# A change to a kernel

A Trainium2 kernel in Tile. Each change is traced through the code before it is run; then its result is given, and at the end why.

## The kernel

This version passes the check below.

~~~python
from contextlib import ExitStack
import concourse.bass as bass
import concourse.tile as tile
from concourse import mybir, bass_isa
from concourse.bass import ds
from concourse.ap import dram_disjoint_views
from concourse.masks import make_identity, make_upper_triangular
from concourse._compat import with_exitstack
F32 = mybir.dt.float32
BF16 = mybir.dt.bfloat16
I32 = mybir.dt.int32
U32 = mybir.dt.uint32
I16 = mybir.dt.int16
AF = mybir.ActivationFunctionType
ALU = mybir.AluOpType
AX = mybir.AxisListType
P = 128
QMAX = 127.0
MAGIC = 12582912.0
LN_EPS = 1e-5
@with_exitstack
def adaln_ffn_kernel(
    ctx: ExitStack,
    tc: tile.TileContext,
    xT: bass.AP,
    langs: bass.AP,
    small: bass.AP,
    w_gate: bass.AP,
    w_up: bass.AP,
    w_down: bass.AP,
    w_gate_T: bass.AP,
    w_up_T: bass.AP,
    w_down_T: bass.AP,
    W1: bass.AP,
    b1: bass.AP,
    W2: bass.AP,
    b2: bass.AP,
    gamma: bass.AP,
    beta: bass.AP,
    Wr: bass.AP,
    Wx: bass.AP,
    out: bass.AP,
):
    nc = tc.nc
    B, _, KC, S = xT.shape
    T = B * S
    NL1, D, A = W1.shape
    E = Wr.shape[1]
    I = w_gate_T.shape[1] // KC
    LR = (small.shape[1] - 2 * D - 2) // KC
    R = 16
    NL0 = LR // R
    NJ = S // P
    NT = T // P
    NM = (I + P - 1) // P
    rows = [min(P, I - m * P) for m in range(NM)]
    assert D == KC * P and S == 512 and LR <= P and rows[-1] % 32 == 0 and A % 32 == 0 and A < P
    const = ctx.enter_context(tc.tile_pool(name="const", bufs=1))
    dram = ctx.enter_context(tc.tile_pool(name="dram", bufs=1, space=bass.MemoryType.DRAM))
    psum = None
    def bank(name):
        return psum.tile([P, 512], F32, tag="ps", name=name)
    ident = const.tile([P, P], F32, name="ident")
    make_identity(nc, ident)
    pcol = const.tile([P, 1], F32, name="pcol")
    nc.gpsimd.iota(pcol, pattern=[[0, 1]], base=0, channel_multiplier=1, allow_small_or_imprecise_dtypes=True)
    def act_scale(top, sig, name):
        scale = const.tile([P, 1], F32, name=f"{name}_scale")
        nc.vector.tensor_scalar(scale, sig, top, 1.0 / QMAX, ALU.mult, ALU.mult)
        inv = const.tile([P, 1], F32, name=f"{name}_inv")
        nc.vector.reciprocal(inv, scale)
        return scale, inv
    ROW = D + 4
    CAP = T + P
    lists = dram.tile([E * CAP + P, ROW], F32, name="lists")
    own_rows = dram_disjoint_views(lists, 2 * NT)
    rt = ctx.enter_context(tc.tile_pool(name="rt", bufs=1))
    pad = rt.tile([P, ROW], F32, name="pad")
    nc.vector.memset(pad, 0.0)
    nc.gpsimd.iota(pad[:, D : D + 1].bitcast(I32), pattern=[[0, 1]], base=T, channel_multiplier=1)
    upper = rt.tile([P, P], BF16, name="upper")
    make_upper_triangular(nc, upper, diag=False)
    ones = rt.tile([P, P], BF16, name="ones")
    nc.vector.memset(ones, 1.0)
    iot = rt.tile([P, NJ, E], F32, name="iot")
    nc.gpsimd.iota(iot, pattern=[[0, NJ], [1, E]], base=0, channel_multiplier=0, allow_small_or_imprecise_dtypes=True)
    start = rt.tile([P, NJ, E], F32, name="start")
    nc.gpsimd.iota(
        start, pattern=[[0, NJ], [CAP, E]], base=0, channel_multiplier=0, allow_small_or_imprecise_dtypes=True
    )
    half = rt.tile([P, NJ], F32, name="half")
    nc.vector.memset(half, -0.5)
    sofar = rt.tile([P, E], BF16, name="sofar")
    nc.vector.memset(sofar, 0.0)
    full = NM - 1
    last = rows[-1]
    assert 2 * last == P and KC == 2
    with tc.tile_pool(name="l0", bufs=1) as l0, tc.tile_pool(name="vp", bufs=2) as vp, tc.tile_pool(
        name="adw", bufs=2
    ) as adw:
        wgT = l0.tile([P, KC, I], BF16, name="wgT")
        wuT = l0.tile([P, KC, I], BF16, name="wuT")
        wdT = l0.tile([P, NM, D], BF16, name="wdT")
        swg = l0.tile([P, NM], F32, name="swg")
        swu = l0.tile([P, NM], F32, name="swu")
        swd = l0.tile([P, KC], F32, name="swd")
        x_sb = l0.tile([P, B, KC, S], F32, name="x_sb")
        yq = l0.tile([P, B, KC, S], BF16, name="yq")
        HB = B // 2
        PAIR = (2 * full + 1) * S
        lower = l0.tile([P, HB // 2 * PAIR], F32, name="lower")
        upper_ = l0.tile([P, HB // 2 * PAIR], F32, name="upper_")
        NY = 2 * KC * S
        spots = [lower[:, HB // 2 * PAIR - (3 - k) * NY :][:, :NY] for k in range(3)]
        spots.append(upper_[:, HB // 2 * PAIR - NY :])
        y_pairs = [sp.rearrange("p (z c t) -> p z c t", z=2, c=KC) for sp in spots]
        hmax = l0.tile([P, HB, NM], F32, name="hmax")
        def h_pair(k):
            return (lower if k < HB // 2 else upper_)[:, k % 2 * PAIR : (k % 2 + 1) * PAIR]
        def h_full(k):
            return h_pair(k)[:, : 2 * full * S].rearrange("p (m z t) -> p m z t", z=2, t=S)
        def h_last(k):
            return h_pair(k)[:, 2 * full * S :]
        def rounded(dst, src, inv):
            v = vp.tile([P, 3 * S], I16, tag="v", name="v")
            shape = list(src.shape)[1:]
            n = shape[0] if len(shape) == 1 else shape[0] * shape[1]
            v = v[:, :n] if len(shape) == 1 else v[:, :n].rearrange("p (a b) -> p a b", b=shape[1])
            nc.scalar.activation(v, src, AF.Copy, scale=inv)
            return lambda: nc.vector.tensor_scalar(dst, v, QMAX, -QMAX - 1.0, ALU.min, ALU.max)
        batches = [dict() for _ in range(B)]
        langs_sb = l0.tile([P, HB + 2 * B], I32, name="langs_sb")
        wr = l0.tile([P, KC, E], F32, name="wr")
        def fetch_adapter(b):
            st = batches[b]
            l = nc.sync.value_load(langs_sb[0:1, HB + B + b : HB + B + b + 1], min_val=0, max_val=NL1 - 1)
            st["w1"] = w1 = adw.tile([P, KC, A], F32, name="w1")
            nc.sync.dma_start(w1, W1[ds(l, 1)].rearrange("o (c p) a -> p (o c) a", p=P))
            st["w2"] = w2 = adw.tile([A + 1, D], F32, name="w2")
            nc.sync.dma_start(w2[:A], W2[ds(l, 1)].rearrange("o a h -> (o a) h"))
            nc.sync.dma_start(w2[A : A + 1], b2[ds(l, 1)])
            st["b1c"] = b1c = adw.tile([A, 1], F32, name="b1c")
            nc.sync.dma_start(b1c, b1[ds(l, 1)].rearrange("o a -> a o"))
            st["gam"] = gam = adw.tile([P, D], F32, name="gam")
            nc.sync.dma_start(gam, gamma[ds(l, 1)].rearrange("o d -> (o d)").partition_broadcast(P))
            st["bet"] = bet = adw.tile([P, D], F32, name="bet")
            nc.sync.dma_start(bet, beta[ds(l, 1)].rearrange("o d -> (o d)").partition_broadcast(P))
        with tc.tile_pool(name="hw", bufs=1) as hw, tc.tile_pool(
            name="wide", bufs=4, space=bass.MemoryType.PSUM
        ) as wide, tc.manual_schedule():
            def banks(name):
                return wide.tile([P, 2 * S], F32, tag="pw", name=name)
            HR = P // 2
            assert LR == HR
            nc.scalar.dma_start(langs_sb, langs)
            small_sb = hw.tile([P, KC * LR + D + 2 + D], F32, name="small_sb")
            nc.sync.dma_start(small_sb, small)
            aT = small_sb[:, : KC * LR].rearrange("p (c r) -> p c r", r=LR)
            bT = small_sb[:, KC * LR :][:, :D]
            clips = small_sb[:, KC * LR + D :][:, :2]
            emb_sb = small_sb[:NL0, KC * LR + D + 2 :]
            taken = 0
            def piece(w, a, b):
                nonlocal taken
                raw = upper_[:, taken : taken + a * b]
                taken += a * b
                nc.sync.dma_start(raw, w)
                return raw.rearrange("p (a b) -> p a b", b=b)
            for b in range(4):
                nc.sync.dma_start(x_sb[:, b], xT[b])
            raw_g = piece(w_gate, NM, D)
            for b in range(4, B):
                nc.sync.dma_start(x_sb[:, b], xT[b])
            raw_u = piece(w_up, NM, D)
            raw_gT = piece(w_gate_T, KC, I)
            raw_uT = piece(w_up_T, KC, I)
            raw_d = piece(w_down, KC, I)
            raw_dT = piece(w_down_T, NM, D)
            assert taken <= HB // 2 * PAIR - NY
            nc.sync.dma_start(wr, Wr.rearrange("(c p) e -> p c e", p=P))
            nc.sync.dma_start(lists[E * CAP :], pad)
            sig = hw.tile([P, 2], F32, name="sig")
            nc.scalar.activation(sig, clips, AF.Sigmoid)
            warm = hw.tile([P, 2], F32, name="warm")
            nc.scalar.activation(warm, sig, AF.Silu)
            idf = hw.tile([P, HB + B], F32, name="idf")
            nc.vector.tensor_copy(idf, langs_sb[:, : HB + B])
            prow = hw.tile([P, 1], F32, name="prow")
            nc.vector.tensor_copy(prow[:HR], pcol[:HR])
            nc.vector.tensor_scalar(prow[HR:], pcol[HR:], float(HR), None, ALU.subtract)
            off = hw.tile([P, HB], F32, name="off")
            nc.vector.tensor_scalar(off, idf[:, :HB], float(R), prow, ALU.mult, ALU.subtract)
            low = hw.tile([P, HB], F32, name="low")
            nc.vector.tensor_scalar(low, off, 0.0, None, ALU.is_le)
            mask = hw.tile([P, HB], F32, name="mask")
            nc.vector.scalar_tensor_tensor(mask, off, -float(R), low, ALU.is_gt, ALU.mult)
            hot = hw.tile([NL0, B], F32, name="hot")
            nc.vector.tensor_scalar(hot, idf[:NL0, HB:], pcol[:NL0], None, ALU.is_equal)
            emb = hw.tile([P, KC, B], F32, name="emb")
            pe = banks("pe")
            for c in range(KC):
                nc.tensor.matmul(
                    pe[:, c * B : (c + 1) * B], lhsT=emb_sb[:, c * P : (c + 1) * P], rhs=hot, start=True, stop=True
                )
            nc.vector.tensor_copy(emb.rearrange("p c b -> p (c b)"), pe[:, : KC * B])
            ymax = hw.tile([P, HB], F32, name="ymax")
            def abs_max(dst, src):
                nc.vector.tensor_reduce(dst, src, AX.X, ALU.max, apply_absolute_value=True)
            def lora_in(k):
                pr = banks("pr")
                for c in range(KC):
                    for z in range(2):
                        nc.tensor.matmul(
                            pr[z * HR : (z + 1) * HR, :S],
                            lhsT=aT[:, c],
                            rhs=x_sb[:, 2 * k + z, c],
                            start=c == 0,
                            stop=c == KC - 1,
                        )
                t = hw.tile([P, S], F32, tag="t", bufs=2, name="t")
                nc.scalar.activation(t, pr[:, :S], AF.Copy, scale=mask[:, k : k + 1])
                return t
            def lora_out(k, t):
                for c in range(KC):
                    py = banks("py")
                    for z in range(2):
                        zs = slice(z * HR, (z + 1) * HR)
                        nc.tensor.matmul(
                            py[:, z * S : (z + 1) * S], lhsT=bT[zs, c * P : (c + 1) * P], rhs=t[zs], start=True, stop=True
                        )
                    for z in range(2):
                        b = 2 * k + z
                        nc.scalar.activation(
                            y_pairs[k][:, z, c], py[:, z * S : (z + 1) * S], AF.Identity, bias=emb[:, c, b : b + 1]
                        )
            def row_scales(name, raw, scale):
                top = hw.tile(list(scale.shape), F32, name=f"top_{name}")
                abs_max(top, raw)
                nc.vector.tensor_scalar(scale, top, 1.0 / QMAX, None, ALU.mult)
                inv = hw.tile(list(scale.shape), F32, name=f"inv_{name}")
                nc.vector.reciprocal(inv, scale)
                return inv
            def across(pi, at, col, n):
                nc.tensor.transpose(pi[:, at : at + n], col.to_broadcast([n, P]), ident[:n, :n])
            def spread(inv):
                pi = banks("pi")
                for m in range(NM):
                    across(pi, m * P, inv[: rows[m], m : m + 1], rows[m])
                return pi
            def weight_in(name, raw_T, pi):
                wq = hw.tile([P, KC, I], I16, tag="wq", bufs=2, name=f"wq_{name}")
                nc.vector.tensor_tensor(wq, raw_T, pi[:, :I].unsqueeze(1).to_broadcast([P, KC, I]), ALU.mult)
                return wq.rearrange("p c i -> p (c i)")
            def abs_max_all(dst, stats, name):
                own = hw.tile([P, 1], F32, name=name)
                nc.vector.tensor_reduce(own, stats, AX.X, ALU.max)
                pi = banks("pi")
                across(pi, 0, own, P)
                nc.vector.tensor_reduce(dst, pi[:, :P], AX.X, ALU.max)
            ts = {0: lora_in(0)}
            for k in range(HB):
                if k + 1 < HB:
                    ts[k + 1] = lora_in(k + 1)
                if k == 0:
                    inv_g = row_scales("g", raw_g, swg)
                elif k == 3:
                    inv_u = row_scales("u", raw_u, swu)
                    pi_g = spread(inv_g)
                    wq_g = weight_in("g", raw_gT, pi_g)
                lora_out(k, ts.pop(k))
                abs_max(ymax[:, k : k + 1], y_pairs[k].rearrange("p z c t -> p (z c t)"))
            nc.scalar.copy(wgT.rearrange("p c i -> p (c i)"), wq_g)
            ytop = hw.tile([P, 1], F32, name="ytop")
            abs_max_all(ytop, ymax, "ytop_own")
            pi_u = spread(inv_u)
            sx, rx = act_scale(ytop, sig[:, 0:1], "x")
            def round_y(b):
                return rounded(
                    yq[:, b].rearrange("p c t -> p (c t)"), y_pairs[b // 2][:, b % 2].rearrange("p c t -> p (c t)"), rx
                )
            for w_scale in (swg, swu):
                nc.vector.tensor_scalar(w_scale, w_scale, sx, None, ALU.mult)
            first = round_y(0)
            second = round_y(1)
            wq_u = weight_in("u", raw_uT, pi_u)
            first()
            nc.vector.tensor_copy(wuT.rearrange("p c i -> p (c i)"), wq_u)
            second()
            def gate_chunk(k, m, by_pool):
                ms = slice(m * P, (m + 1) * P)
                h = h_full(k)[:, m].rearrange("p z t -> p (z t)")
                pg, pu = banks("pg"), banks("pu")
                for p, w in ((pg, wgT), (pu, wuT)):
                    for c in range(KC):
                        for z in range(2):
                            nc.tensor.matmul(
                                p[:, z * S : (z + 1) * S],
                                lhsT=w[:, c, ms],
                                rhs=yq[:, 2 * k + z, c],
                                start=c == 0,
                                stop=c == KC - 1,
                            )
                finish(h, pg, pu, m, by_pool)
            def finish(h, pg, pu, m, by_pool):
                n = h.shape[1]
                g = hw.tile([P, 2 * S], F32, bufs=3, tag="g", name="g")[:, :n]
                nc.scalar.activation(g, pg[:, :n], AF.Silu, scale=swg[:, m : m + 1])
                if by_pool:
                    u = hw.tile([P, 2 * S], F32, bufs=2, tag="u", name="u")
                    nc.scalar.activation(u, pu[:, :n], AF.Copy, scale=swu[:, m : m + 1])
                    nc.gpsimd.tensor_tensor(h, u, g, ALU.mult)
                else:
                    nc.vector.scalar_tensor_tensor(h, pu[:, :n], swu[:, m : m + 1], g, ALU.mult, ALU.mult)
            def last_chunk(k):
                pg, pu = banks("pg"), banks("pu")
                for p, w in ((pg, wgT), (pu, wuT)):
                    for c in range(KC):
                        for z in range(2):
                            nc.tensor.matmul(
                                p[z * last : (z + 1) * last, :S],
                                lhsT=w[:, c, full * P :],
                                rhs=yq[:, 2 * k + z, c],
                                start=c == 0,
                                stop=c == KC - 1,
                            )
                finish(h_last(k), pg, pu, full, False)
            def chunk_max(k, m):
                src = h_last(k) if m == full else h_full(k)[:, m].rearrange("p z t -> p (z t)")
                abs_max(hmax[:, k, m : m + 1], src)
            for k in range(HB):
                later = [b for b in (2 * k + 2, 2 * k + 3) if b < B]
                gate_chunk(k, 0, True)
                gate_chunk(k, 1, False)
                gate_chunk(k, 2, True)
                seconds = [round_y(b) for b in later]
                chunk_max(k, 0)
                chunk_max(k, 1)
                for second in seconds:
                    second()
                gate_chunk(k, 4, True)
                gate_chunk(k, 3, False)
                chunk_max(k, 2)
                last_chunk(k)
                chunk_max(k, 3)
                chunk_max(k, full)
                chunk_max(k, 4)
                if k == 0:
                    inv_d = row_scales("d", raw_d, swd)
                    fetch_adapter(0)
                    fetch_adapter(1)
                elif k == 1:
                    pi = banks("pi")
                    for c in range(KC):
                        across(pi, c * P, inv_d[:, c : c + 1], P)
                    wq_d = hw.tile([P, NM, D], I16, tag="wqd", name="wq_d")
                    nc.vector.tensor_tensor(wq_d, raw_dT, pi[:, :D].unsqueeze(1).to_broadcast([P, NM, D]), ALU.mult)
                    nc.vector.tensor_copy(wdT.rearrange("p m h -> p (m h)"), wq_d.rearrange("p m h -> p (m h)"))
            htop = l0.tile([P, 1], F32, name="htop")
            abs_max_all(htop, hmax.rearrange("p b k -> p (b k)"), "htop_own")
            sh, rh = act_scale(htop, sig[:, 1:2], "h")
            nc.vector.tensor_scalar(swd, swd, sh, None, ALU.mult)
        psum = ctx.enter_context(tc.tile_pool(name="psum", bufs=8, space=bass.MemoryType.PSUM))
        with tc.tile_pool(name="ad", bufs=2) as ad:
            ha_sb = [ad.tile([A + 1, S], F32, bufs=1, name=f"ha{k}") for k in range(2)]
            for ha in ha_sb:
                nc.gpsimd.memset(ha[A : A + 1], 1.0)
            flat = yq.rearrange("p b c t -> p (b c t)")
            hq_sb = [
                flat[:, k * full * S : (k + 1) * full * S].rearrange("p (m t) -> p m t", t=S) for k in range(2)
            ]
            hl_sb = [flat[:, (2 * full + k) * S : (2 * full + k + 1) * S] for k in range(2)]
            def quantise(b):
                batches[b]["hq"] = hq = hq_sb[b % 2]
                batches[b]["x"] = x_sb[:, b]
                h = h_full(b // 2)[:, :, b % 2]
                for m0, m1 in ((0, 1), (1, 3), (3, 5)) if b == 0 else ((0, 3), (3, 5)):
                    rounded(hq[:, m0:m1], h[:, m0:m1], rh)()
                if b % 2 == 0:
                    rounded(hl_sb[b // 2 % 2], h_last(b // 2), rh)()
            def down_and_add(b):
                hq, xb = batches[b].pop("hq"), batches[b]["x"]
                zs = slice(b % 2 * last, (b % 2 + 1) * last)
                for c in range(KC):
                    pd = bank("pd")
                    cs = slice(c * P, (c + 1) * P)
                    for m in range(full):
                        nc.tensor.matmul(pd, lhsT=wdT[:, m, cs], rhs=hq[:, m], start=m == 0, stop=False)
                    nc.tensor.matmul(pd, lhsT=wdT[zs, full, cs], rhs=hl_sb[b // 2 % 2][zs], start=False, stop=True)
                    nc.vector.scalar_tensor_tensor(xb[:, c], pd, swd[:, c : c + 1], xb[:, c], ALU.mult, ALU.add)
            def adapter_in(b):
                st = batches[b]
                ph = bank("ph")
                for c in range(KC):
                    nc.tensor.matmul(
                        ph[:A], lhsT=st["w1"][:, c], rhs=st["x"][:, c], start=c == 0, stop=c == KC - 1
                    )
                st["ha"] = ha = ha_sb[b % 2]
                nc.scalar.activation(ha[:A], ph[:A], AF.Relu, bias=st["b1c"])
            def turn_x(b):
                batches[b]["xtok"] = xtok = ad.tile([P, NJ, D], F32, name="xtok")
                for j in range(0, NJ, 2):
                    pt = bank("pt2")
                    for k in range(2):
                        for c in range(KC):
                            nc.tensor.transpose(
                                pt[:, k * D + c * P : k * D + (c + 1) * P],
                                batches[b]["x"][:, c, (j + k) * P : (j + k + 1) * P],
                                ident,
                            )
                    nc.scalar.copy(xtok[:, j : j + 2].rearrange("p t d -> p (t d)"), pt)
                nc.sync.dma_start(out[b * S : (b + 1) * S].rearrange("(j p) d -> p j d", p=P), xtok)
            def adapter_out_and_moments(b):
                st = batches[b]
                st["row"] = row = ad.tile([P, NJ, ROW], F32, bufs=3, name="row")
                mv = ad.tile([P, NJ, 2], F32, name="mv")
                for j in range(0, NJ, 2):
                    pz = bank("pz")
                    for k in range(2):
                        nc.tensor.matmul(
                            pz[:, k * D : (k + 1) * D],
                            lhsT=st["ha"][:, (j + k) * P : (j + k + 1) * P],
                            rhs=st["w2"],
                            start=True,
                            stop=True,
                        )
                    nc.vector.tensor_tensor(
                        row[:, j : j + 2, :D], pz.rearrange("p (k d) -> p k d", d=D), st["xtok"][:, j : j + 2], ALU.add
                    )
                    for k in range(2):
                        sq = ad.tile([P, 6], F32, bufs=4, name="sq")
                        nc.vector.bn_stats(sq, row[:, j + k, :D])
                        nc.vector.bn_aggr(mv[:, j + k], sq)
                va = ad.tile([P, NJ], F32, name="va")
                nc.vector.tensor_scalar(va, mv[:, :, 1], LN_EPS, None, ALU.add)
                r0 = ad.tile([P, NJ], F32, name="r0")
                nc.gpsimd.tensor_tensor(r0, va, half, ALU.pow)
                for j in range(NJ):
                    z = row[:, j, :D]
                    nc.vector.scalar_tensor_tensor(z, z, mv[:, j, 0:1], st["gam"], ALU.subtract, ALU.mult)
                st["va"], st["r0"] = va, r0
            def norm(b):
                st = batches[b]
                row, va, r0 = st["row"], st["va"], st["r0"]
                q = ad.tile([P, NJ], F32, name="q")
                nc.vector.tensor_tensor(q, r0, r0, ALU.mult)
                nc.vector.tensor_tensor(q, q, va, ALU.mult)
                nc.vector.tensor_scalar(q, q, -0.5, 1.5, ALU.mult, ALU.add)
                rstd = ad.tile([P, NJ], F32, name="rstd")
                nc.vector.tensor_tensor(rstd, r0, q, ALU.mult)
                for j in range(NJ):
                    z = row[:, j, :D]
                    nc.vector.scalar_tensor_tensor(z, z, rstd[:, j : j + 1], st["bet"], ALU.mult, ALU.add)
            def turn_z(b):
                st = batches[b]
                st["zT"] = zT = ad.tile([P, KC, S], F32, name="zT")
                for c in range(KC):
                    pt = bank("pt3")
                    for j in range(NJ):
                        nc.tensor.transpose(
                            pt[:, j * P : (j + 1) * P], st["row"][:, j, c * P : (c + 1) * P], ident
                        )
                    nc.scalar.copy(zT[:, c], pt)
            def choose(b):
                st = batches[b]
                pl = bank("pl")
                for j in range(NJ):
                    for c in range(KC):
                        nc.tensor.matmul(
                            pl[:, j * E : (j + 1) * E],
                            lhsT=st["zT"][:, c, j * P : (j + 1) * P],
                            rhs=wr[:, c],
                            start=c == 0,
                            stop=c == KC - 1,
                        )
                lg = ad.tile([P, NJ, E], F32, name="lg")
                nc.vector.tensor_copy(lg.rearrange("p t e -> p (t e)"), pl[:, : NJ * E])
                top = ad.tile([P, NJ, 8], F32, name="top")
                idx = ad.tile([P, NJ, 8], U32, name="idx")
                for j in range(NJ):
                    nc.vector.max(top[:, j], lg[:, j])
                    nc.vector.max_index(idx[:, j], top[:, j], lg[:, j])
                idxf = ad.tile([P, NJ, 2], F32, name="idxf")
                nc.vector.tensor_copy(idxf, idx[:, :, 0:2])
                st["hot"] = hot = [ad.tile([P, NJ, E], F32, name=f"hot{k}") for k in range(2)]
                for k in range(2):
                    nc.vector.tensor_tensor(
                        hot[k], iot, idxf[:, :, k : k + 1].to_broadcast([P, NJ, E]), ALU.is_equal
                    )
                st["both"] = both = ad.tile([P, NJ, E], BF16, name="both")
                nc.vector.tensor_tensor(both, hot[0], hot[1], ALU.add)
                gap = ad.tile([P, NJ], F32, name="gap")
                nc.vector.tensor_tensor(gap, top[:, :, 0], top[:, :, 1], ALU.subtract)
                th = ad.tile([P, NJ], F32, name="th")
                nc.scalar.activation(th, gap, AF.Tanh, scale=0.5)
                row = st["row"]
                nc.gpsimd.iota(
                    row[:, :, D : D + 1].bitcast(I32), pattern=[[P, NJ]], base=b * S, channel_multiplier=1
                )
                nc.vector.tensor_scalar(row[:, :, D + 1], th, 0.5, 0.5, ALU.mult, ALU.add)
                nc.vector.tensor_scalar(row[:, :, D + 2], th, -0.5, 0.5, ALU.mult, ALU.add)
                nc.vector.tensor_copy(row[:, :, D + 3], idxf[:, :, 0])
            def hand_out(b):
                st = batches[b]
                both, hot = st["both"], st["hot"]
                pr = bank("prank")
                rank = pr[:, : NJ * E]
                nc.tensor.matmul(rank, lhsT=upper, rhs=both.rearrange("p t e -> p (t e)"), start=True, stop=False)
                for j in range(NJ):
                    rj = pr[:, j * E : (j + 1) * E]
                    for i in range(j):
                        nc.tensor.matmul(rj, lhsT=ones, rhs=both[:, i], start=False, stop=False)
                    nc.tensor.matmul(rj, lhsT=ones, rhs=sofar, start=False, stop=j == NJ - 1)
                grown = ad.tile([P, E], BF16, name="grown")
                with nc.allow_low_precision(reason="counts of at most 32"):
                    nc.vector.tensor_reduce(grown, both.rearrange("p t e -> p e t"), AX.X, ALU.add)
                    nc.vector.tensor_tensor(sofar, sofar, grown, ALU.add)
                place = ad.tile([P, NJ, E], F32, name="place")
                nc.vector.tensor_tensor(
                    place.rearrange("p t e -> p (t e)"), rank, start.rearrange("p t e -> p (t e)"), ALU.add
                )
                slot = ad.tile([P, NJ, 2], F32, name="slot")
                for k in range(2):
                    nc.vector.tensor_tensor(hot[k], hot[k], place, ALU.mult)
                    nc.vector.tensor_reduce(slot[:, :, k], hot[k], AX.X, ALU.add)
                sloti = ad.tile([P, NJ, 2], I32, bufs=3, name="sloti")
                nc.vector.tensor_copy(sloti, slot)
                for j in range(NJ):
                    for k in range(2):
                        nc.gpsimd.indirect_dma_start(
                            out=own_rows[(b * NJ + j) * 2 + k],
                            out_offset=bass.IndirectOffsetOnAxis(ap=sloti[:, j, k : k + 1], axis=0),
                            in_=st["row"][:, j],
                            in_offset=None,
                        )
            with tc.manual_schedule(engines={mybir.EngineType.SP, mybir.EngineType.PE}):
                quantise(0)
                for i in range(B + 3):
                    if 1 <= i <= B:
                        adapter_in(i - 1)
                    if 3 <= i:
                        hand_out(i - 3)
                    if 1 <= i <= B:
                        turn_x(i - 1)
                    if i + 1 < B:
                        quantise(i + 1)
                    if i < B:
                        down_and_add(i)
                    if 2 <= i < B + 2:
                        turn_z(i - 2)
                    if 1 <= i <= B:
                        adapter_out_and_moments(i - 1)
                    if 1 <= i and i + 1 < B:
                        fetch_adapter(i + 1)
                    if 2 <= i < B + 2:
                        choose(i - 2)
                    if 1 <= i <= B:
                        norm(i - 1)
    NBLK = 2 * T // P + E - 1
    pn = bank("pn")
    nc.tensor.matmul(pn[:E, 0:1], lhsT=sofar, rhs=ones[:, 0:1], start=True, stop=True)
    nc.tensor.matmul(pn[0:1, E : 2 * E], lhsT=ones[:, 0:1], rhs=sofar, start=True, stop=True)
    ends = rt.tile([1, E], F32, name="ends")
    nc.vector.tensor_tensor(ends, pn[0:1, E : 2 * E], start[0:1, 0], ALU.add)
    endi = rt.tile([1, E], I32, name="endi")
    nc.vector.tensor_copy(endi, ends)
    for e in range(E):
        r = nc.sync.value_load(endi[0:1, e : e + 1], min_val=e * CAP, max_val=e * CAP + T)
        nc.sync.dma_start(lists[ds(r, P)], pad)
    nb = rt.tile([E, 1], F32, name="nb")
    nc.vector.tensor_scalar(nb, pn[:E, 0:1], 1.0 / P, (P - 1) / (2.0 * P), ALU.mult, ALU.add)
    nc.vector.tensor_scalar(nb, nb, MAGIC, -MAGIC, ALU.add, ALU.add)
    tri = rt.tile([E, E], F32, name="tri")
    make_upper_triangular(nc, tri)
    onesf = rt.tile([E, P], F32, name="onesf")
    nc.vector.memset(onesf, 1.0)
    pc = bank("pc")
    nc.tensor.matmul(pc[:E, 0:1], lhsT=tri, rhs=nb, start=True, stop=True)
    cum = rt.tile([E, 1], F32, name="cum")
    nc.vector.tensor_copy(cum, pc[:E, 0:1])
    NW = 3
    RUN = NBLK // NW
    assert NBLK == NW * RUN
    number = rt.tile([P, NBLK], F32, name="number")
    nc.gpsimd.iota(
        number.rearrange("p (k s) -> p k s", s=NW),
        pattern=[[1, RUN], [RUN, NW]],
        base=0,
        channel_multiplier=0,
        allow_small_or_imprecise_dtypes=True,
    )
    after = rt.tile([E, NBLK], F32, name="after")
    nc.vector.tensor_scalar(after, number[:E], cum, None, ALU.is_ge)
    before_ = rt.tile([E, NBLK], F32, name="before_")
    nc.vector.tensor_scalar(before_, after, nb, None, ALU.mult)
    pe_ = bank("pe_")
    nc.tensor.matmul(pe_[:, :NBLK], lhsT=onesf, rhs=after, start=True, stop=True)
    nc.tensor.matmul(pe_[0:1, P : P + NBLK], lhsT=onesf[:, 0:1], rhs=before_, start=True, stop=True)
    expert = rt.tile([P, NBLK], F32, name="expert")
    nc.vector.tensor_copy(expert, pe_[:, :NBLK])
    first = rt.tile([1, NBLK], F32, name="first")
    nc.vector.tensor_tensor(first, number[0:1], pe_[0:1, P : P + NBLK], ALU.subtract)
    nc.vector.tensor_scalar(first, first, float(P), None, ALU.mult)
    nc.vector.scalar_tensor_tensor(first, expert[0:1], float(CAP), first, ALU.mult, ALU.add)
    nc.vector.tensor_scalar(first, first, float(E * CAP), None, ALU.min)
    wexp = rt.tile([1, NBLK], F32, name="wexp")
    nc.vector.tensor_scalar(wexp, expert[0:1], float(E - 1), None, ALU.min)
    fresh = rt.tile([1, NBLK], F32, name="fresh")
    nc.vector.memset(fresh, 1.0)
    nc.vector.tensor_tensor(fresh[:, NW:], wexp[:, NW:], wexp[:, :-NW], ALU.not_equal)
    steer = rt.tile([1, NBLK, 3], I32, name="steer")
    nc.vector.tensor_copy(steer[:, :, 0], first)
    nc.vector.tensor_scalar(steer[:, :, 1], wexp, float(P), None, ALU.mult)
    nc.vector.tensor_copy(steer[:, :, 2], fresh)
    GU = 2 * I
    AHEAD = 4
    NH = 3
    wsb = ctx.enter_context(tc.tile_pool(name="wsb", bufs=1))
    gu_sb = [wsb.tile([P, KC, GU], F32, name=f"gu{s}") for s in range(NW)]
    dn_sb = [wsb.tile([P, NM, D], F32, name=f"dn{s}") for s in range(NW)]
    hid_sb = [wsb.tile([P, NM, P], F32, name=f"hid{s}") for s in range(NH)]
    for hid in hid_sb:
        nc.gpsimd.memset(hid[:last, full], 0.0)
    mo = ctx.enter_context(tc.tile_pool(name="mo", bufs=3))
    steps = {}
    def fetch_rows(i):
        r = nc.sync.value_load(steer[0:1, i, 0:1], min_val=0, max_val=E * CAP)
        xb = mo.tile([P, ROW], F32, bufs=AHEAD + 4, name="xb")
        nc.sync.dma_start(xb, lists[ds(r, P)])
        steps[i] = dict(xb=xb)
    def fetch_gate_up(i):
        st = steps[i]
        st["w"] = nc.sync.value_load(steer[0:1, i, 1:2], min_val=0, max_val=(E - 1) * P)
        st["f"] = nc.sync.value_load(steer[0:1, i, 2:3], min_val=0, max_val=1)
        st["gu"] = gu_sb[i % NW]
        nc.sync.dma_start(
            st["gu"].rearrange("p c n -> p (c n)"),
            Wx[ds(st["w"], P), : KC * GU],
            cond=st["f"] > 0,
            bounds_check="skip_entire_dma",
        )
    def fetch_down(i):
        st = steps[i]
        st["dn"] = dn_sb[i % NW]
        nc.sync.dma_start(
            st["dn"].rearrange("p m d -> p (m d)"),
            Wx[ds(st["w"], P), KC * GU :],
            cond=st["f"] > 0,
            bounds_check="skip_entire_dma",
        )
    def turn(i):
        st = steps[i]
        xb = st["xb"]
        pt = bank("pt4")
        for c in range(KC):
            nc.tensor.transpose(pt[:, c * P : (c + 1) * P], xb[:, c * P : (c + 1) * P], ident)
        xbT = mo.tile([P, KC, P], F32, name="xbT")
        nc.scalar.copy(xbT.rearrange("p c t -> p (c t)"), pt[:, :D])
        st["xbT"] = xbT
        m0 = mo.tile([P, 1], F32, name="m0")
        nc.vector.tensor_scalar(m0, xb[:, D + 3 : D + 4], expert[:, i : i + 1], None, ALU.is_equal)
        dw = mo.tile([P, 1], F32, name="dw")
        nc.vector.tensor_tensor(dw, xb[:, D + 1 : D + 2], xb[:, D + 2 : D + 3], ALU.subtract)
        wt = mo.tile([P, 1], F32, name="wt")
        nc.vector.scalar_tensor_tensor(wt, dw, m0, xb[:, D + 2 : D + 3], ALU.mult, ALU.add)
        st["wt"] = wt
    def gate_up(i):
        st = steps[i]
        gu, xbT = st["gu"], st["xbT"]
        pa, pb, pd = bank("pga"), bank("pgb"), bank("pgc")
        spots = [(pa, m * P) for m in range(4)] + [(pb, m * P) for m in range(4)] + [(pd, 0), (pd, P), (pd, 2 * P)]
        hid = hid_sb[i % NH]
        g = mo.tile([P, NM, P], F32, name="g")
        for n, (bk, at) in enumerate(spots):
            for c in range(KC):
                nc.tensor.matmul(
                    bk[:, at : at + P], lhsT=gu[:, c, n * P : (n + 1) * P], rhs=xbT[:, c], start=c == 0, stop=c == KC - 1
                )
        nc.scalar.activation(g[:, :4].rearrange("p m t -> p (m t)"), pa, AF.Silu)
        nc.vector.tensor_tensor(
            hid[:, :4].rearrange("p m t -> p (m t)"), pb, g[:, :4].rearrange("p m t -> p (m t)"), ALU.mult
        )
        nc.scalar.activation(g[:, 4], pd[:, :P], AF.Silu)
        nc.vector.tensor_tensor(hid[:, 4], pd[:, P : 2 * P], g[:, 4], ALU.mult)
        nc.scalar.activation(g[last : 2 * last, 5], pd[:last, 2 * P : 3 * P], AF.Silu)
        nc.vector.tensor_tensor(
            hid[last : 2 * last, 5], pd[last : 2 * last, 2 * P : 3 * P], g[last : 2 * last, 5], ALU.mult
        )
        st["hid"] = hid
    def down(i):
        st = steps.pop(i)
        hid, dn = st["hid"], st["dn"]
        po = bank("po")
        for m in range(NM):
            nc.tensor.matmul(po[:, :D], lhsT=hid[:, m], rhs=dn[:, m], start=m == 0, stop=m == NM - 1)
        y = mo.tile([P, D], F32, name="y")
        nc.vector.tensor_scalar(y, po[:, :D], st["wt"], None, ALU.mult)
        nc.gpsimd.indirect_dma_start(
            out=out,
            out_offset=bass.IndirectOffsetOnAxis(ap=st["xb"][:, D : D + 1].bitcast(I32), axis=0),
            in_=y,
            in_offset=None,
            compute_op=ALU.add,
        )
    assert full == 5 and last * 2 == P
    with tc.manual_schedule(engines={mybir.EngineType.SP, mybir.EngineType.PE}):
        fetch_rows(0)
        for i in range(NW):
            if i > 0:
                fetch_rows(i)
            fetch_gate_up(i)
            if i < NW - 1:
                fetch_down(i)
        for i in range(NW, AHEAD):
            fetch_rows(i)
        turn(0)
        for i in range(NBLK):
            gate_up(i)
            if i + AHEAD < NBLK:
                fetch_rows(i + AHEAD)
            if i + NW < NBLK:
                fetch_gate_up(i + NW)
            if i + 1 < NBLK:
                turn(i + 1)
            if i > 0:
                down(i - 1)
            if i + NW - 1 < NBLK:
                fetch_down(i + NW - 1)
        down(NBLK - 1)
_INS = ["L1_cond_W1", "L1_cond_b1", "L1_cond_W2", "L1_cond_b2", "L1_cond_gamma", "L1_cond_beta", "L1_ffn_Wr"]
def kernel(**inputs):
    import numpy as _np
    import concourse.bacc as _bacc
    import concourse.tile as _tile
    from concourse import mybir as _mybir
    from concourse.bass_utils import run_bass_kernel_spmd as _run
    nc = _bacc.Bacc("TRN2", target_bir_lowering=False, num_devices=1)
    arrays, args = {}, {}
    def give(name, a):
        a = _np.ascontiguousarray(a)
        arrays[f"in_{name}_dram"] = a
        args[name] = nc.dram_tensor(f"in_{name}_dram", a.shape, _mybir.dt.from_np(a.dtype), kind="ExternalInput").ap()
    for name in _INS:
        give(name, inputs[name])
    B, S, D = inputs["x"].shape
    give("x", _np.asarray(inputs["x"]).reshape(B, S, D // 128, 128).transpose(0, 3, 2, 1))
    l0, l1 = (_np.asarray(inputs[f"itok_B_0_{n}"]).astype(_np.int32) for n in (3, 8))
    pairs = _np.repeat(l0.reshape(-1, 2).T, 64, axis=0)
    give("languages", _np.concatenate([pairs, _np.tile(_np.concatenate([l0, l1]), (128, 1))], axis=1))
    LR = inputs["L0_cond_lora_A"].shape[0] * inputs["L0_cond_lora_A"].shape[1]
    a = _np.asarray(inputs["L0_cond_lora_A"]).reshape(LR, D // 128, 128).transpose(2, 1, 0).reshape(128, -1)
    b = _np.tile(_np.asarray(inputs["L0_cond_lora_B"]).transpose(0, 2, 1).reshape(LR, D), (128 // LR, 1))
    clips = _np.tile(_np.concatenate([inputs["L0_ffn_clip_x"], inputs["L0_ffn_clip_down"]]), (128, 1))
    emb = _np.asarray(inputs["L0_cond_lang_embed"])
    give("L0_small", _np.concatenate([a, b, clips, _np.tile(emb, (128 // emb.shape[0], 1))], axis=1))
    def chunks(w):
        w = _np.asarray(w)
        if w.shape[0] % 128:
            w = _np.concatenate([w, w[-64:]])
        return w.reshape(-1, 128, w.shape[1]).transpose(1, 0, 2).reshape(128, -1)
    for name in ("w_gate", "w_up", "w_down"):
        w = _np.asarray(inputs[f"L0_ffn_{name}"])
        give(f"L0_ffn_{name}", chunks(w))
        give(f"L0_ffn_{name}_T", chunks(w.T))
    Wg, Wu, Wd = (_np.asarray(inputs[f"L1_ffn_{n}"]) for n in ("Wg", "Wu", "Wd"))
    E, D, I = Wg.shape
    gu = [Wg[..., :512], Wu[..., :512], Wg[..., 512:640], Wu[..., 512:640], Wg[..., 640:], Wu[..., 640:]]
    gu = _np.concatenate(gu, axis=2).reshape(E, D // 128, 128, 2 * I).transpose(0, 2, 1, 3).reshape(E, 128, -1)
    dn = _np.concatenate([Wd[:, :640], Wd[:, 640:], Wd[:, 640:]], axis=1)
    dn = dn.reshape(E, 6, 128, D).transpose(0, 2, 1, 3).reshape(E, 128, -1)
    give("L1_ffn_W", _np.concatenate([gu, dn], axis=2).reshape(E * 128, -1))
    out = nc.dram_tensor("out_0_dram", (B * S + 128, D), _mybir.dt.float32, kind="ExternalOutput").ap()
    order = ["x", "languages", "L0_small"]
    order += [f"L0_ffn_{n}" for n in ("w_gate", "w_up", "w_down", "w_gate_T", "w_up_T", "w_down_T")]
    order += [f"L1_cond_{n}" for n in ("W1", "b1", "W2", "b2", "gamma", "beta")] + ["L1_ffn_Wr", "L1_ffn_W"]
    with _tile.TileContext(nc) as tc:
        adaln_ffn_kernel(tc, *(args[name] for name in order), out)
    r = _run(nc, [arrays], core_ids=[0])
    return r.results[0]["out_0_dram"][: B * S].reshape(B, S, D)
~~~

## The check

Each version is built for the chip and then run in the instruction-level simulator with its race detector on. The run must end, and the outputs must be finite and agree with the reference within bounds. A version can fail by a data race, a semaphore race, a deadlock, NaN or inf, wrong values, a read of memory that it has not written, or a refusal by the build. The simulator fills memory that was never written with NaN and refuses most reads of bytes that still belong to an earlier tile. Tile gives a tile its slot at its first write; tiles of one tag take their slots in the order in which the code first writes them, while other ready work may be reordered; a deadlock over slots is found when the kernel is built. The race detector takes semaphore waits and drains, with what follows from them, as order. Queue order serves between TensorE's matmuls and transposes, except in the row-tile case below; on another engine it does not order a compute instruction's write after an earlier compute instruction's read, whatever the distance. It also counts as data races, when nothing orders them, two engines on one PSUM bank and 32-partition quadrant, reads included; two matmuls from different row tiles of one tiling mode into one bank and quadrant; and two Pool instructions in which different Q7 cores both read or both write the same 16 partitions, the cores being counted from each operand's start partition. A wait on an engine's compute instruction covers its earlier compute instructions. Most reads of SBUF or PSUM bytes last written under another tensor's name are refused, padding included.

## Change 1, to the kernel above

~~~diff
--- before.py
+++ after.py
@@ -58,6 +58,7 @@
     const = ctx.enter_context(tc.tile_pool(name="const", bufs=1))
     dram = ctx.enter_context(tc.tile_pool(name="dram", bufs=1, space=bass.MemoryType.DRAM))
     psum = None
+    tables = ExitStack()
     def bank(name):
         return psum.tile([P, 512], F32, tag="ps", name=name)
     ident = const.tile([P, P], F32, name="ident")
@@ -359,7 +360,7 @@
             abs_max_all(htop, hmax.rearrange("p b k -> p (b k)"), "htop_own")
             sh, rh = act_scale(htop, sig[:, 1:2], "h")
             nc.vector.tensor_scalar(swd, swd, sh, None, ALU.mult)
-        psum = ctx.enter_context(tc.tile_pool(name="psum", bufs=8, space=bass.MemoryType.PSUM))
+        psum = tables.enter_context(tc.tile_pool(name="psum", bufs=8, space=bass.MemoryType.PSUM))
         with tc.tile_pool(name="ad", bufs=2) as ad:
             ha_sb = [ad.tile([A + 1, S], F32, bufs=1, name=f"ha{k}") for k in range(2)]
             for ha in ha_sb:
@@ -578,13 +579,20 @@
     cum = rt.tile([E, 1], F32, name="cum")
     nc.vector.tensor_copy(cum, pc[:E, 0:1])
     NW = 3
-    RUN = NBLK // NW
-    assert NBLK == NW * RUN
+    SURE = 2 * T // P
+    RUN = SURE // NW
     number = rt.tile([P, NBLK], F32, name="number")
     nc.gpsimd.iota(
-        number.rearrange("p (k s) -> p k s", s=NW),
+        number[:, : NW * RUN].rearrange("p (k s) -> p k s", s=NW),
         pattern=[[1, RUN], [RUN, NW]],
         base=0,
+        channel_multiplier=0,
+        allow_small_or_imprecise_dtypes=True,
+    )
+    nc.gpsimd.iota(
+        number[:, NW * RUN :],
+        pattern=[[1, NBLK - NW * RUN]],
+        base=NW * RUN,
         channel_multiplier=0,
         allow_small_or_imprecise_dtypes=True,
     )
@@ -607,6 +615,9 @@
     fresh = rt.tile([1, NBLK], F32, name="fresh")
     nc.vector.memset(fresh, 1.0)
     nc.vector.tensor_tensor(fresh[:, NW:], wexp[:, NW:], wexp[:, :-NW], ALU.not_equal)
+    used = rt.tile([1, 1], I32, name="used")
+    nc.tensor.matmul(pc[0:1, 8:9], lhsT=nb, rhs=onesf[:, 0:1], start=True, stop=True)
+    nc.vector.tensor_copy(used, pc[0:1, 8:9])
     steer = rt.tile([1, NBLK, 3], I32, name="steer")
     nc.vector.tensor_copy(steer[:, :, 0], first)
     nc.vector.tensor_scalar(steer[:, :, 1], wexp, float(P), None, ALU.mult)
@@ -620,11 +631,22 @@
     hid_sb = [wsb.tile([P, NM, P], F32, name=f"hid{s}") for s in range(NH)]
     for hid in hid_sb:
         nc.gpsimd.memset(hid[:last, full], 0.0)
-    mo = ctx.enter_context(tc.tile_pool(name="mo", bufs=3))
+    mo = ctx.enter_context(tc.tile_pool(name="mo", bufs=1))
+    tables.close()
+    psum = ctx.enter_context(tc.tile_pool(name="psum2", bufs=1, space=bass.MemoryType.PSUM))
+    turns = {}
+    def in_turn(make, name, n, shape):
+        of, at = turns.setdefault(name, ([], [0]))
+        if len(of) < n:
+            of.append(make.tile(shape, F32, name=f"{name}{len(of)}"))
+        at[0] += 1
+        return of[(at[0] - 1) % n]
+    def bank(name):
+        return in_turn(psum, "bank", 8, [P, 512])
     steps = {}
     def fetch_rows(i):
         r = nc.sync.value_load(steer[0:1, i, 0:1], min_val=0, max_val=E * CAP)
-        xb = mo.tile([P, ROW], F32, bufs=AHEAD + 4, name="xb")
+        xb = in_turn(mo, "xb", AHEAD + 4, [P, ROW])
         nc.sync.dma_start(xb, lists[ds(r, P)])
         steps[i] = dict(xb=xb)
     def fetch_gate_up(i):
@@ -653,14 +675,14 @@
         pt = bank("pt4")
         for c in range(KC):
             nc.tensor.transpose(pt[:, c * P : (c + 1) * P], xb[:, c * P : (c + 1) * P], ident)
-        xbT = mo.tile([P, KC, P], F32, name="xbT")
+        xbT = in_turn(mo, "xbT", 3, [P, KC, P])
         nc.scalar.copy(xbT.rearrange("p c t -> p (c t)"), pt[:, :D])
         st["xbT"] = xbT
-        m0 = mo.tile([P, 1], F32, name="m0")
+        m0 = in_turn(mo, "m0", 3, [P, 1])
         nc.vector.tensor_scalar(m0, xb[:, D + 3 : D + 4], expert[:, i : i + 1], None, ALU.is_equal)
-        dw = mo.tile([P, 1], F32, name="dw")
+        dw = in_turn(mo, "dw", 3, [P, 1])
         nc.vector.tensor_tensor(dw, xb[:, D + 1 : D + 2], xb[:, D + 2 : D + 3], ALU.subtract)
-        wt = mo.tile([P, 1], F32, name="wt")
+        wt = in_turn(mo, "wt", 3, [P, 1])
         nc.vector.scalar_tensor_tensor(wt, dw, m0, xb[:, D + 2 : D + 3], ALU.mult, ALU.add)
         st["wt"] = wt
     def gate_up(i):
@@ -669,7 +691,7 @@
         pa, pb, pd = bank("pga"), bank("pgb"), bank("pgc")
         spots = [(pa, m * P) for m in range(4)] + [(pb, m * P) for m in range(4)] + [(pd, 0), (pd, P), (pd, 2 * P)]
         hid = hid_sb[i % NH]
-        g = mo.tile([P, NM, P], F32, name="g")
+        g = in_turn(mo, "g", 3, [P, NM, P])
         for n, (bk, at) in enumerate(spots):
             for c in range(KC):
                 nc.tensor.matmul(
@@ -692,7 +714,7 @@
         po = bank("po")
         for m in range(NM):
             nc.tensor.matmul(po[:, :D], lhsT=hid[:, m], rhs=dn[:, m], start=m == 0, stop=m == NM - 1)
-        y = mo.tile([P, D], F32, name="y")
+        y = in_turn(mo, "y", 3, [P, D])
         nc.vector.tensor_scalar(y, po[:, :D], st["wt"], None, ALU.mult)
         nc.gpsimd.indirect_dma_start(
             out=out,
@@ -713,19 +735,40 @@
         for i in range(NW, AHEAD):
             fetch_rows(i)
         turn(0)
-        for i in range(NBLK):
+        for i in range(SURE):
             gate_up(i)
             if i + AHEAD < NBLK:
                 fetch_rows(i + AHEAD)
-            if i + NW < NBLK:
-                fetch_gate_up(i + NW)
-            if i + 1 < NBLK:
-                turn(i + 1)
+            fetch_gate_up(i + NW)
+            turn(i + 1)
             if i > 0:
                 down(i - 1)
-            if i + NW - 1 < NBLK:
-                fetch_down(i + NW - 1)
-        down(NBLK - 1)
+            fetch_down(i + NW - 1)
+        down(SURE - 1)
+    n_used = nc.values_load(used[0:1, 0:1], min_val=SURE, max_val=NBLK)
+    with ExitStack() as ifs:
+        for i in range(SURE, NBLK, 2):
+            ifs.enter_context(tc.If(n_used > i))
+            with tc.manual_schedule(engines={mybir.EngineType.SP, mybir.EngineType.PE}):
+                gate_up(i)
+                if i + AHEAD < NBLK:
+                    fetch_rows(i + AHEAD)
+                if i + NW < NBLK:
+                    fetch_gate_up(i + NW)
+                turn(i + 1)
+                gate_up(i + 1)
+                if i + 1 + AHEAD < NBLK:
+                    fetch_rows(i + 1 + AHEAD)
+                if i + 1 + NW < NBLK:
+                    fetch_gate_up(i + 1 + NW)
+                if i + 2 < NBLK:
+                    turn(i + 2)
+                down(i)
+                if i + NW - 1 < NBLK:
+                    fetch_down(i + NW - 1)
+                down(i + 1)
+                if i + NW < NBLK:
+                    fetch_down(i + NW)
 _INS = ["L1_cond_W1", "L1_cond_b1", "L1_cond_W2", "L1_cond_b2", "L1_cond_gamma", "L1_cond_beta", "L1_ffn_Wr"]
 def kernel(**inputs):
     import numpy as _np
~~~

### Trace

1. Hunks in order.
   - `tables = ExitStack()` is added, and the old `psum` pool (8 slots of tag "ps") moves from `ctx` into it.
   - `number` is filled by two iotas, split at `NW * RUN`, with `SURE = 2 * T // P`. The divisibility assert goes.
   - `used` [1,1] I32 comes from a matmul into `pc[0:1, 8:9]`.
   - `mo` becomes `bufs=1`, `tables.close()` runs, and pool `psum2` opens. `in_turn` hands out fixed tiles, and `bank` is redefined over it.
   - `xb`, `xbT`, `m0`, `dw`, `wt`, `g` and `y` come from `in_turn`.
   - The main loop stops at `SURE`. The tail becomes nested `tc.If(n_used > i)` blocks of two steps each.

2. Sizes. `y_pairs` has four entries and `h_pair` uses `HB // 2` with `k % 2`, so HB=4, B=8, T=4096, NT=32. That agrees with "counts of at most 32". SURE = 8192/128 = 64, RUN = 21, NW*RUN = 63, and NBLK = 63+E. The old assert makes NBLK a multiple of 3, so E is a multiple of 3, and `vector.max` gives eight values per row, so E=9 looks the natural candidate. The tail calls `turn(i + 1)` and `gate_up(i + 1)` unguarded, so NBLK-64 must be even, meaning E odd. E=9 gives 72 and fits. An even E, such as 12, would raise a KeyError at `turn(75)`. The shape of `Wr` is not printed, so this stays a residual risk.

3. Does the new numbering cover each block once? Position i<63 holds i//3 + 21*(i%3): positions 0,1,2 hold 0,21,42; position 31 holds 10+21=31; positions 60,61,62 hold 20,41,62. The second iota has base 63 and nine elements, so positions 63..71 hold 63..71. All 72 numbers appear once, and from 63 on position equals number. The two Pool instructions write disjoint columns, both from start partition 0, so each core keeps its own partitions. `number` is fully written before `after` reads it.

4. Is `n_used` right and in range? `nb` is [E,1], and `lhsT=nb, rhs=onesf[:, 0:1]` contracts over E partitions to one element, the sum of the block counts. The rounding by MAGIC makes each count ceil(count/128): 0 gives 0.496, which rounds to 0; 1 gives about 0.504, which rounds to 1. The sum is at least 8192/128 = 64 and at most 64+E-1 = NBLK, so the `min_val` and `max_val` bounds hold. The value is an integer in fp32, and the copy to I32 is exact.

5. Is the extra matmul into `pc` safe? Column 0 was written by the `tri` matmul and read by VectorE into `cum`; column 8 is a different column. With `start=True` the has_written bits of the bank are cleared but not its data, as the Trainium skill's PSUM page states, and nothing accumulates there. PE writing while VectorE reads that bank would be a collision, but both touch tile `pc`, and Tile serialises two engines on one bank of one tensor. Both matmuls contract over the same E partitions, so there is one row tile. `pc` and `pe_` are separate slots of eight.

6. Does anything use the old pool after `tables.close()`? The last uses of `pn` are in `ends` and `nb`, of `pe_` in `expert` and `first`, and of `pc` in `used`; all stand above the close. `steer` reads SBUF tiles only. The old closures that call `bank` all ran earlier, and the rebinding comes before `turn(0)`. `psum2` holds eight tiles of 128 x 512 fp32, one bank each: exactly 16 KiB per partition, which fits only because the old pool is closed. The close is not last-in-first-out against `wsb` and `mo`, but those are SBUF.

7. Do fixed tiles alter space or tags? Each gets its own name (`xb0`..`xb7`, `g0`..`g2`), as `ha0`/`ha1` already do under `bufs=1`. The counts equal the old `bufs`, so SBUF use is unchanged.

8. Could a fixed tile be overwritten while needed? In the first tail pair, i=64, the order is gate_up(64), rows 68, gu(67), turn(65), gate_up(65), rows 69, gu(68), turn(66), down(64), fetch_down(66), down(65), fetch_down(67).
   - `gu`: 67 takes slot 1, last read by gate_up(64), already written above it. 68 takes slot 2, after gate_up(65).
   - `dn`: 66 takes slot 0, whose reader `down(63)` is `down(SURE - 1)`. 67 takes slot 1, after down(64).
   - `wt`: 64, 65 and 66 are live together in three slots. `hid`: 64 and 65 in three. `xb`: rows 69 take slot 5, last used by step 61.
   - Banks: 3+1+3+1 = 8, then `po` takes the oldest, whose readers precede it in the code.

   Every reuse is later in program order than its last reader, so Tile's tracking sees it. With tiles fixed there is no slot to wait for, so no slot cycle arises.

9. Same-engine reuse: VectorE writes `dw` and reads it, then rewrites that slot three steps later. Queue order alone does not serve for this write after read. Between them VectorE writes `hid`, PE's `down` waits on that, and VectorE's `y` waits on PE. A wait on an engine's compute instruction covers its earlier compute instructions, so the earlier read is ordered. `wt` read by `y(i)` is likewise followed by `hid` writes, later PE work and VectorE waits on it before turn(i+3) recurs.

10. Loop ends. In the SURE loop, i=63 fetches rows 67, gu 66, turn(64), down(62) and fetch_down(65); then down(63) follows. For i=68: rows none, gu(71), turn(69), turn(70), fetch_down(70) and (71). For i=70: turn(71) only, no further fetches, down(70) and down(71). Nothing is missing and nothing is popped twice with NBLK=72. The register `w` for step 68 is loaded inside If 64 and used by fetch_down(68) inside nested If 66, so the load dominates the use.

11. Odd `n_used`, for instance 65: the pair 64,65 runs. Block 65 has expert = E, `first` clipped to E*CAP, and reads `pad`, written by `nc.sync.dma_start(lists[E * CAP :], pad)`. Its weights are zero and its token rows start at T, within the 128 spare output rows. The prefetched weights of blocks that are not run go to unread tiles.

12. `fresh` compares position i with i-3, the same gu/dn slot. At 63 it compares number 63 with number 20, so it refetches when the experts differ. The first three are 1, so no slot is read unwritten. A skipped If skips all later fetches too, since the Ifs nest.

13. Can the Ifs themselves hang or race? `nc.values_load` reads `used`, written by VectorE just above, and the condition is the same number on every engine. Each inner `manual_schedule` opens and closes inside its If. How the builder joins semaphores over an untaken If is not printed.

14. Weighing: no certain fault was found. The riskiest new access is the reuse of weight and PSUM tiles across the If boundary, closed by `down(SURE - 1)` standing before the Ifs and by the program-order reuse in step 8. What remains is E being even (a build refusal) and the handling of nested Ifs. The forecast is that the version passes.

Verdict before the run: it passes the check (chance of passing: 75 in 100).

### Result

The version passed the check.

## Why change 1 passed

A near version deadlocked:

~~~text
DeadlockException: Deadlock detected!
Tile xbT_8337 (needed by I-8269, BassTileConditionalBlock from kernel.py::737) is waiting for a slot of tag 'xbT' (without tag= or offset=, a tile's tag is its name) of pool 'mo' (bufs=3); only 2 of that tag's slots are held (by xbT_8045, xbT_8234), but this control-flow block can't start until as many are free as its body uses.
If the tiles on a line above must be live at the same time, raise bufs= for their tag or give some of them another tag.
  line 806, in kernel: with _tile.TileContext(nc) as tc:
~~~

From that version to this one (the hunks that bear on the fault; 4 others are left out):

~~~diff
--- before.py
+++ after.py
@@ -631,9 +632,20 @@
     for hid in hid_sb:
         nc.gpsimd.memset(hid[:last, full], 0.0)
-    mo = ctx.enter_context(tc.tile_pool(name="mo", bufs=3))
+    mo = ctx.enter_context(tc.tile_pool(name="mo", bufs=1))
+    tables.close()
+    psum = ctx.enter_context(tc.tile_pool(name="psum2", bufs=1, space=bass.MemoryType.PSUM))
+    turns = {}
+    def in_turn(make, name, n, shape):
+        of, at = turns.setdefault(name, ([], [0]))
+        if len(of) < n:
+            of.append(make.tile(shape, F32, name=f"{name}{len(of)}"))
+        at[0] += 1
+        return of[(at[0] - 1) % n]
+    def bank(name):
+        return in_turn(psum, "bank", 8, [P, 512])
     steps = {}
     def fetch_rows(i):
         r = nc.sync.value_load(steer[0:1, i, 0:1], min_val=0, max_val=E * CAP)
-        xb = mo.tile([P, ROW], F32, bufs=AHEAD + 4, name="xb")
+        xb = in_turn(mo, "xb", AHEAD + 4, [P, ROW])
         nc.sync.dma_start(xb, lists[ds(r, P)])
         steps[i] = dict(xb=xb)
@@ -664,12 +676,12 @@
         for c in range(KC):
             nc.tensor.transpose(pt[:, c * P : (c + 1) * P], xb[:, c * P : (c + 1) * P], ident)
-        xbT = mo.tile([P, KC, P], F32, name="xbT")
+        xbT = in_turn(mo, "xbT", 3, [P, KC, P])
         nc.scalar.copy(xbT.rearrange("p c t -> p (c t)"), pt[:, :D])
         st["xbT"] = xbT
-        m0 = mo.tile([P, 1], F32, name="m0")
+        m0 = in_turn(mo, "m0", 3, [P, 1])
         nc.vector.tensor_scalar(m0, xb[:, D + 3 : D + 4], expert[:, i : i + 1], None, ALU.is_equal)
-        dw = mo.tile([P, 1], F32, name="dw")
+        dw = in_turn(mo, "dw", 3, [P, 1])
         nc.vector.tensor_tensor(dw, xb[:, D + 1 : D + 2], xb[:, D + 2 : D + 3], ALU.subtract)
-        wt = mo.tile([P, 1], F32, name="wt")
+        wt = in_turn(mo, "wt", 3, [P, 1])
         nc.vector.scalar_tensor_tensor(wt, dw, m0, xb[:, D + 2 : D + 3], ALU.mult, ALU.add)
         st["wt"] = wt
~~~

The easiest place to break was the boundary between the `SURE` loop and `tc.If(n_used > i)`. `turn(64)` writes an `xbT` before the first If, and `gate_up(64)` reads it inside. The near version made each `xbT` with `mo.tile([P, KC, P], F32, name="xbT")`, three slots of one tag.

Its message states the deciding rule: a control-flow block "can't start until as many are free as its body uses". Two slots were held, so one of three was free, while the body of every pair but the last calls `turn(i + 1)` and `turn(i + 2)`: at least two new tiles. One holder is likely the tile from `turn(64)`, written before the first If and read inside it. The message does not say which steps the two holders belong to.

Here `in_turn(mo, "xbT", 3, [P, KC, P])` returns one of three persistent tiles, each under its own name and first written before the Ifs. The Ifs only rewrite tiles that already hold their slots, so they need no free slot of `mo`. `m0`, `dw`, `wt` and the PSUM banks go the same way. Reuse then becomes ordinary read and write dependence on one tile, which Tile tracks.

On a chip. No chip run of this version is shown, and a pass in the simulator leaves that open.

The trace in hindsight. The forecast was right, and step 8 decided it: "With tiles fixed there is no slot to wait for, so no slot cycle arises." It did not state the message's rule on control-flow blocks, but the reason covers it. One claim is false, the last sentence of step 9. In the `SURE` loop `y(i)` is in the pass before `turn(i + 3)`, and only the `hid` writes of `gate_up(i + 2)` stand between them on VectorE. The `down(i + 2)` that waits on those writes comes after `turn(i + 3)`, so no trip through PE orders the read of `wt` before its rewrite. That order rests on Tile's own tracking of the fixed `wt` tile. The chain given for `dw` does hold in the order of the code, but `manual_schedule` lists only SP and PE here, so on VectorE the order of `dw` too rests on Tile's own tracking. The slots in steps 8 and 10 recount correctly: 67 and 64 both fall on `gu` slot 1, 69 and 61 on `xb` slot 5, and a pair takes 3+1+3+1 banks before `po`. Step 2's E=9 was a guess, since the shape of `Wr` is not printed; the pass settles only that the tail does not run off its end, so E is odd. Step 13 left the builder's handling of an untaken If open; the pass settles that for the simulated input only.

To carry over. When steps of a pipelined loop move into Tile conditional blocks, check for each tag how many slots are free when the block is to start, against how many of them its body uses. Tiles written before the block and reused in it ask for no free slot.
